# A change to a kernel

A Trainium2 kernel in raw Bass. Each change is traced through the code before it is run; then its result is given, and at the end why.

## The inputs

From the reference program:

~~~python
kernel_name = 'mk_macaron_d1_jaxref_r8_b4f904'
~~~

The reference program's inputs, by name, type and shape:

~~~text
L0_attn_u: float32 [8, 512, 128]
L0_attn_WA: float32 [128, 128]
L0_attn_WB: float32 [128, 128]
L0_attn_WAf: float32 [128, 128]
L0_attn_WBf: float32 [128, 128]
L0_attn_w1: float32 [1, 128]
L0_attn_w2: float32 [1, 128]
L0_attn_b: float32 [1]
L0_attn_Wc: float32 [1, 128]
L0_ffn_centroids: float32 [64, 128]
L0_ffn_expert_biases: float32 [64]
L0_ffn_Ws_up: float32 [128, 64]
L0_ffn_Ws_down: float32 [64, 128]
L0_ffn_W_up: float32 [64, 128, 64]
L0_ffn_W_down: float32 [64, 64, 128]
~~~

## The kernel

This version passes the check below. Parts that the changes do not touch are left out, as marked.

~~~python
from contextlib import ExitStack
import concourse.bass as bass
from concourse import mybir
B, T, D = 8, 512, 128
E, F, TOPK = 64, 64, 8
P = 128
NB = T // P
R = P // E
# ... lines 9 to 17 stand in the diff
NPIECE = 4
JP = NJ // NPIECE
LN_EPS = 1e-5
# ... lines 21 to 66 stand in the diff
def build(nc, x, ident_in, cent_t, ebias, ws_up, ws_down, w_up, w_down, wb, wb_t, wbf, wbf_t, w1, w2, b_in, out):
    fp32, fp32r = mybir.dt.float32, mybir.dt.float32r
    ALU, ACT, AX = mybir.AluOpType, mybir.ActivationFunctionType, mybir.AxisListType
    ctx = ExitStack()
    with ctx:
        def sb(name, shape, dt=fp32):
            return ctx.enter_context(nc.sbuf_tensor(name, shape, dt))
        def sem(name):
            return ctx.enter_context(nc.semaphore(name))
        wu_raw, wd_raw = sb("wu_raw", [P, NJ, P]), sb("wd_raw", [P, NJ, P])
        wu_hi, wu_lo = sb("wu_hi", [P, NJ, P], fp32r), sb("wu_lo", [P, NJ, P], fp32r)
        wd_hi, wd_lo = sb("wd_hi", [P, NJ, P], fp32r), sb("wd_lo", [P, NJ, P], fp32r)
        SU, SDL, SDH = 0, 3 * F, 3 * F + D
        CE = SDH + D
        A1, A2 = CE + E, CE + E + AW
        I1, I2 = A2 + AW, A2 + 2 * AW
        SW = I2 + AW
        sm_raw = sb("sm_raw", [P, SW])
        sm_hi, sm_lo = sb("sm_hi", [P, SW], fp32r), sb("sm_lo", [P, SW], fp32r)
        wb_sb, wbf_sb = sb("wb_sb", [P, P]), sb("wbf_sb", [P, P])
        ident = sb("ident", [P, P])
        bias_b = sb("bias_b", [P, E])
        b_col, b_half = sb("b_col", [P, 1]), sb("b_half", [P, 1])
        neg_half = sb("neg_half", [P, NB])
# ... lines 91 to 98 stand in the diff
        normed = [sb(f"normed{k}", [P, NB, D]) for k in range(3)]
        xu, t1 = sb("xu", [P, NB, D]), sb("t1", [P, NB, D])
        y_sb = sb("y_sb", [P, T])
        stats = [sb(f"stats{k}", [P, NB, 6]) for k in range(3)]
        mv = [sb(f"mv{k}", [P, NB, 2]) for k in range(3)]
        var_eps = [sb(f"var_eps{k}", [P, NB]) for k in range(3)]
        rstd = [sb(f"rstd{k}", [P, NB]) for k in range(3)]
        th, gamma = sb("th", [P, NB]), sb("gamma", [P, NB])
        u_hi, u_lo = sb("u_hi", [P, T + 2], fp32r), sb("u_lo", [P, T + 2], fp32r)
        e0_hi, e0_lo = sb("e0_hi", [P, P], fp32r), sb("e0_lo", [P, P], fp32r)
        e1_hi, e1_lo = sb("e1_hi", [P, P], fp32r), sb("e1_lo", [P, P], fp32r)
        sig, biased, taken = sb("sig", [P, NB, E]), sb("biased", [P, NB, E]), sb("taken", [P, NB, E])
        top = sb("top", [P, NB, TOPK])
# ... lines 112 to 118 stand in the diff
        side0_rows = side0.rearrange("p (n d) -> p n d", n=NB)
        small_in = [sem(f"small_in{i}") for i in range(3)]
        wu_in, wd_in = [sem(f"wu_in{i}") for i in range(NPIECE)], [sem(f"wd_in{i}") for i in range(NPIECE)]
        consts_set, v_done, sm_hi_done, sm_lo_done = (sem(s) for s in ("consts_set", "v_done", "sm_hi_done", "sm_lo_done"))
        v_copied, half_b_done = sem("v_copied"), sem("half_b_done")
        w_hi_done, w_lo_done = sem("w_hi_done"), sem("w_lo_done")
        up_done, silu_done, gate_done, hi_done = (sem(s) for s in ("up_done", "silu_done", "gate_done", "hi_done"))
        lo_done = [sem("lo_done_vector"), sem("lo_done_pool")]
        down_done, y_copied, y_turned = sem("down_done"), sem("y_copied"), sem("y_turned")
        x_in_done, x_res_done, out_stored = sem("x_in_done"), sem("x_res_done"), sem("out_stored")
        stat_done, mv_done = [sem(f"stat_done{k}") for k in range(3)], [sem(f"mv_done{k}") for k in range(3)]
        eps_done, rstd_done = [sem(f"eps_done{k}") for k in range(3)], [sem(f"rstd_done{k}") for k in range(3)]
        norm_done = [sem(f"norm_done{k}") for k in range(3)]
        def pair(name):
            return [sem(f"{name}{q}") for q in range(2)]
        x_turned, x_hi_done, x_lo_done, aff_done = pair("x_turned"), pair("x_hi_done"), pair("x_lo_done"), pair("aff_done")
        sig_done, bias_done, top_done, taken_done = pair("sig_done"), pair("bias_done"), pair("top_done"), pair("taken_done")
        sel_done, sum_done, sum_eps_done, inv_done = pair("sel_done"), pair("sum_done"), pair("sum_eps_done"), pair("inv_done")
        dup_done, cw_turned, cw_done = pair("dup_done"), pair("cw_turned"), pair("cw_done")
        x1_done, xu_done, u_turned, u_hi_done, u_lo_done = (sem(s) for s in ("x1_done", "xu_done", "u_turned", "u_hi_done", "u_lo_done"))
        att_done, tanh_done, gamma_done, t1_done = (sem(s) for s in ("att_done", "tanh_done", "gamma_done", "t1_done"))
        x2_done, kept_done, out_done = sem("x2_done"), sem("kept_done"), sem("out_done")
# ... lines 141 to 153 stand in the diff
            eng.wait_ge(s, value)
            eng.sem_inc(held, 1)
        def rows(ap, n):
            return ap[:, n * P:(n + 1) * P]
        block = ctx.enter_context(nc.Block())
        @block.sync
        def _(sp):
            def rows_of(dram, c):
                return dram[bass.ds(c, 1), :, :].rearrange("o (n p) d -> p (o n) d", p=P)
            def load_x(c, wait=True):
                if wait:
                    sp.wait_ge(norm_done[0], c)
                sp.dma_start(x_in[:, :, :], rows_of(x, c)).then_inc(x_in_done, 16)
            def load_res(c, wait=True):
                if wait:
                    sp.wait_ge(x1_done, c)
                sp.dma_start(x_res[:, :, :], rows_of(x, c)).then_inc(x_res_done, 16)
            def store(c):
                sp.wait_ge(out_done, c + 1)
                sp.dma_start(rows_of(out, c), out_sb[:, :, :]).then_inc(out_stored, 16)
            load_x(0, wait=False)
            sp.dma_start(sm_raw[:, CE:CE + E], cent_t).then_inc(small_in[0], 16)
            sp.dma_start(ident[:, :], ident_in).then_inc(small_in[0], 16)
            sp.dma_start(bias_b[:, :], ebias.partition_broadcast(P)).then_inc(small_in[0], 16)
            for i in range(NPIECE):
                js = slice(i * JP, (i + 1) * JP)
# ... lines 180 to 183 left out
            load_res(1)
            with sp.Fori(2, B - 1) as c:
                load_x(c + 1)
                store(c - 2)
                sp.wait_ge(out_stored, 16 * (c - 1))
                load_res(c)
            store(B - 3)
            sp.wait_ge(out_stored, 16 * (B - 2))
            load_res(B - 1)
            store(B - 2)
            store(B - 1)
            sp.wait_ge(out_stored, 16 * B)
        @block.gpsimd
        def _(pool):
            def rstd_of(k, c):
                hold(pool, mv_done[k], c + 1)
                nc.gpsimd.tensor_scalar_add(var_eps[k][:, :], mv[k][:, :, 1], LN_EPS).then_inc(eps_done[k], 1)
                pool.wait_ge(eps_done[k], c + 1)
                nc.gpsimd.tensor_tensor(rstd[k][:, :], var_eps[k][:, :], neg_half[:, :], ALU.pow).then_inc(rstd_done[k], 1)
            def spread(q, n):
                pool.wait_ge(inv_done[q], n + 1)
                nc.gpsimd.tensor_tensor(
# ... lines 206 to 224 stand in the diff
                    if ph.at.get("gamma") == t:
                        hold(pool, tanh_done, ph.mid + 1)
                        nc.gpsimd.tensor_scalar(gamma[:, :], th[:, :], 0.5, 0.5, ALU.mult, ALU.add).then_inc(gamma_done, 1)
                    if ph.at.get("keep") == t:
                        if ph.post is not None:
                            pool.wait_ge(out_done, ph.post + 1)
                        hold(pool, x2_done, ph.keep + 1)
                        nc.gpsimd.tensor_copy(x2_kept[:, :, :], x2[:, :, :]).then_inc(kept_done, 1)
                    if ph.at.get("cw") == t:
                        spread(1 - ph.q, ph.prep[0])
# ... lines 235 to 240 stand in the diff
        def _(act):
            def x_high(q, n):
                act.wait_ge(x_turned[q], n + 1)
# ... lines 244 to 274 stand in the diff
                nc.scalar.copy(e0_hi[:, 0:1], side1[:, 0:1])
                nc.scalar.copy(e1_hi[:, P - 1:P], side1[:, T - 1:T]).then_inc(u_hi_done, 1)
            def phase(ph):
# ... lines 278 to 289 stand in the diff
                        sigmoid(1 - ph.q, ph.prep[0])
                    if ph.at.get("cw_copy") == t:
                        cw_copy(1 - ph.q, ph.prep[0])
                    if ph.at.get("u_hi") == t:
                        u_high(ph.mid)
                    if ph.at.get("tanh") == t:
                        act.wait_ge(att_done, ph.mid + 1)
                        nc.scalar.activation(th[:, :].unsqueeze(2), att[:, :, D:D + 1], ACT.Tanh, bias=b_half[:, :],
                                             scale=0.5).then_inc(tanh_done, 1)
            def split_high(hi, raw, arrived, i):
                js = slice(i * JP, (i + 1) * JP)
                act.wait_ge(arrived[i], 16)
                nc.scalar.copy(hi[:, js, :], raw[:, js, :]).then_inc(w_hi_done, 1)
            act.dma_start(sm_raw[:, SU + F:SU + 2 * F], ws_up).then_inc(small_in[1], 16)
            act.dma_start(sm_raw[0:F, SDL:SDL + D], ws_down).then_inc(small_in[1], 16)
            act.dma_start(sm_raw[F:P, SDH:SDH + D], ws_down).then_inc(small_in[1], 16)
            act.dma_start(sm_raw[:, A1:A1 + D], wb_t).then_inc(small_in[1], 16)
            act.dma_start(sm_raw[:, A2:A2 + D], wbf_t).then_inc(small_in[1], 16)
            act.dma_start(sm_raw[:, I1:I1 + D], ident_in).then_inc(small_in[1], 16)
            act.dma_start(sm_raw[:, I2:I2 + D], ident_in).then_inc(small_in[1], 16)
            act.wait_ge(consts_set, 1)
            act.dma_start(sm_raw[:, I1 + D:I1 + D + 1], w1).then_inc(small_in[2], 16)
            act.dma_start(sm_raw[:, I2 + D:I2 + D + 1], w2).then_inc(small_in[2], 16)
            act.dma_start(wb_sb[:, :], wb).then_inc(small_in[2], 16)
            act.dma_start(wbf_sb[:, :], wbf).then_inc(small_in[2], 16)
            act.dma_start(b_col[:, :], b_in.partition_broadcast(P)).then_inc(small_in[2], 16)
            for i in range(NPIECE):
                js = slice(i * JP, (i + 1) * JP)
                act.dma_start(wd_raw[:, js, :], w_down[:, js, :]).then_inc(wd_in[i], 16)
            act.wait_ge(small_in[0], 48)
            nc.scalar.copy(sm_hi[:, CE:CE + E], sm_raw[:, CE:CE + E]).then_inc(sm_hi_done, 1)
            x_high(0, 0)
            sigmoid(0, 0)
            for i in range(NPIECE):
                split_high(wu_hi, wu_raw, wu_in, i)
            act.wait_ge(v_copied, 2)
            nc.scalar.copy(sm_hi[:, 0:CE], sm_raw[:, 0:CE])
# ... lines 327 to 360 stand in the diff
                for m in range(NB):
                    last = nc.vector.max(top[:, m, :], biased[:, m, :])
                last.then_inc(top_done[q], 1)
            def take_top(q, n):
                hold(dve, top_done[q], n + 1)
                for m in range(NB):
                    last = nc.vector.match_replace(taken[:, m, :], top[:, m, :], biased[:, m, :], TAKEN)
                last.then_inc(taken_done[q], 1)
            def select(q, n):
                dve.wait_ge(taken_done[q], n + 1)
                nc.vector.scalar_tensor_tensor(w_sel[:, :, :], taken[:, :, :], TAKEN, sig[:, :, :],
                                               ALU.is_equal, ALU.mult).then_inc(sel_done[q], 1)
            def sum_up(q, n):
                dve.wait_ge(sel_done[q], n + 1)
                nc.vector.reduce_sum(w_sum[:, :], w_sel[:, :, :], axis=AX.X).then_inc(sum_done[q], 1)
            def add_eps(q, n):
                dve.wait_ge(sum_done[q], n + 1)
                nc.vector.tensor_scalar_add(w_eps[:, :], w_sum[:, :], SUM_EPS).then_inc(sum_eps_done[q], 1)
            def invert(q, n):
# ... lines 380 to 395 stand in the diff
                dve.wait_ge(w_hi_done, n)
                nc.vector.tensor_tensor(lo[:, js, :], raw[:, js, :], hi[:, js, :].bitcast(fp32),
                                        ALU.subtract).then_inc(w_lo_done, 1)
            def u_low(c):
                dve.wait_ge(u_hi_done, c + 1)
                for lo, hi, a, b, s in ((u_lo, u_hi, 1, T, 1), (e0_lo, e0_hi, 0, 1, 0), (e1_lo, e1_hi, P - 1, P, T - 1)):
                    last = nc.vector.tensor_tensor(lo[:, a:b], side1[:, s:s + b - a], hi[:, a:b].bitcast(fp32), ALU.subtract)
                last.then_inc(u_lo_done, 1)
            def last_sum(p, c):
                dve.wait_ge(y_turned, p)
                dve.wait_ge(kept_done, c + 1)
                nc.vector.scalar_tensor_tensor(out_sb[:, :, :], side0_rows, 0.5, x2_kept[:, :, :],
                                               ALU.mult, ALU.add).then_inc(out_done, 1)
            def phase(ph):
                q = 1 - ph.q
# ... lines 411 to 431 stand in the diff
                            step(q, n)
                    if ph.at.get("x1") == t:
                        dve.wait_ge(y_turned, ph.p)
# ... lines 435 to 461 stand in the diff
            nc.vector.memset(sm_raw[:, SU + 2 * F:SU + 3 * F], 0.0)
            nc.vector.memset(sm_raw[F:P, SDL:SDL + D], 0.0)
            nc.vector.memset(sm_raw[0:F, SDH:SDH + D], 0.0)
            nc.vector.memset(sm_raw[:, I1 + D:I1 + AW], 0.0)
            nc.vector.memset(sm_raw[:, I2 + D:I2 + AW], 0.0)
            for edge in (u_hi, u_lo):
                nc.vector.memset(edge[:, 0:1].bitcast(fp32), 0.0)
                nc.vector.memset(edge[:, T:T + 2].bitcast(fp32), 0.0)
            for edge in (e0_hi, e0_lo, e1_hi, e1_lo):
                last = nc.vector.memset(edge[:, :].bitcast(fp32), 0.0)
            last.then_inc(consts_set, 1)
# ... lines 473 to 478 stand in the diff
            x_low(0, 0)
            add_bias(0, 0)
            find_top(0, 0)
            take_top(0, 0)
            select(0, 0)
# ... lines 484 to 489 stand in the diff
            nc.vector.tensor_scalar_mul(b_half[:, :], b_col[:, :], 0.5).then_inc(half_b_done, 1)
            dve.wait_ge(v_done, 1)
            nc.vector.tensor_copy(sm_raw[:, A1 + D:A1 + AW], side0[:, 256:258]).then_inc(v_copied, 1)
            nc.vector.tensor_copy(sm_raw[:, A2 + D:A2 + AW], side0[:, 258:260]).then_inc(v_copied, 1)
            dve.wait_ge(sm_hi_done, 2)
            nc.vector.tensor_tensor(sm_lo[:, 0:CE], sm_raw[:, 0:CE], sm_hi[:, 0:CE].bitcast(fp32), ALU.subtract)
            nc.vector.tensor_tensor(sm_lo[:, A1:SW], sm_raw[:, A1:SW], sm_hi[:, A1:SW].bitcast(fp32),
                                    ALU.subtract).then_inc(sm_lo_done, 1)
            over_phases(dve, phase)
            dve.wait_ge(out_stored, 16 * (B - 1))
            last_sum(2 * B, B - 1)
        @block.tensor
        def _(pe):
            def split_product(o, a, b, start, stop):
                nc.tensor.matmul(o, a[0], b[0], start=start, stop=False)
                nc.tensor.matmul(o, a[0], b[1], start=False, stop=False)
                return nc.tensor.matmul(o, a[1], b[0], start=False, stop=stop)
            def small(a, b):
                return sm_hi[:, a:b], sm_lo[:, a:b]
            def turn(dst, src):
                for n in range(NB):
                    last = nc.tensor.transpose(rows(dst, n), src(n), ident[:, :])
                return last
            def turn_x(q, n, k, c):
                pe.wait_ge(norm_done[k], c + 1)
                turn(side1, lambda m: normed[k][:, m, :]).then_inc(x_turned[q], 1)
# ... lines 516 to 527 stand in the diff
            def attention(c):
                pe.wait_ge(u_lo_done, c + 1)
                for m in range(NB):
                    o, a = att[:, m, 0:AW], m * P
                    edge = m in (0, NB - 1)
                    split_product(o, (u_hi[:, a:a + P], u_lo[:, a:a + P]), small(A1, A1 + AW), True, False)
                    last = split_product(o, (u_hi[:, a + 1:a + 1 + P], u_lo[:, a + 1:a + 1 + P]),
                                         small(A2, A2 + AW), False, not edge)
                    if m == 0:
                        last = split_product(o, (e0_hi[:, :], e0_lo[:, :]), small(I1, I1 + AW), False, True)
                    if m == NB - 1:
# ... lines 539 to 545 stand in the diff
                    for h in range(2):
                        s, a = SU + F * (1 - h), h * HT
# ... lines 548 to 567 stand in the diff
                q = 1 - ph.q
# ... lines 569 to 617 stand in the diff
            for t in range(SLOTS - LAG, NT):
                down_product(Phase(2 * B - 1, 1, {}), t)
            pe.wait_ge(out_done, B - 1)
            turn_y(2 * B)
def kernel(L0_attn_u, L0_attn_WA, L0_attn_WB, L0_attn_WAf, L0_attn_WBf, L0_attn_w1, L0_attn_w2, L0_attn_b, L0_attn_Wc,
           L0_ffn_centroids, L0_ffn_expert_biases, L0_ffn_Ws_up, L0_ffn_Ws_down, L0_ffn_W_up, L0_ffn_W_down):
    import numpy as np
    import concourse.bacc as bacc
    from concourse.bass_utils import run_bass_kernel_spmd
    def lay(a):
        return np.ascontiguousarray(a)
    WB, WBf = np.asarray(L0_attn_WB), np.asarray(L0_attn_WBf)
    w_up = np.asarray(L0_ffn_W_up).reshape(E, D, NJ, R).transpose(1, 2, 0, 3).reshape(D, NJ, P)
    w_down = np.asarray(L0_ffn_W_down).reshape(E, NJ, R, D).transpose(0, 2, 1, 3).reshape(P, NJ, D)
    arrays = {
        "x": lay(L0_attn_u), "ident": np.eye(P, dtype=np.float32), "cent_t": lay(np.asarray(L0_ffn_centroids).T),
        "ebias": lay(L0_ffn_expert_biases), "ws_up": lay(L0_ffn_Ws_up), "ws_down": lay(L0_ffn_Ws_down),
        "w_up": lay(w_up), "w_down": lay(w_down), "wb": lay(WB), "wb_t": lay(WB.T), "wbf": lay(WBf), "wbf_t": lay(WBf.T),
        "w1": lay(np.asarray(L0_attn_w1).reshape(D, 1)), "w2": lay(np.asarray(L0_attn_w2).reshape(D, 1)),
        "b": lay(L0_attn_b),
    }
    nc = bacc.Bacc("TRN2", target_bir_lowering=False, num_devices=1)
    args = [nc.dram_tensor(f"in_{k}", a.shape, mybir.dt.from_np(a.dtype), kind="ExternalInput").ap() for k, a in arrays.items()]
    out = nc.dram_tensor("out_0", (B, T, D), mybir.dt.float32, kind="ExternalOutput").ap()
    build(nc, *args, out)
    r = run_bass_kernel_spmd(nc, [{f"in_{k}": a for k, a in arrays.items()}], core_ids=[0])
    return r.results[0]["out_0"]
~~~

## The check

Each version is built for the chip and then run in the instruction-level simulator with its race detector on. The run must end, and the outputs must be finite and agree with the reference within bounds. A version can fail by a data race, a semaphore race, a deadlock, NaN or inf, wrong values, a read of memory that it has not written, or a refusal by the build. The simulator fills memory that was never written with NaN and refuses most reads of bytes that still belong to an earlier tile. The race detector takes semaphore waits and drains, with what follows from them, as order. Queue order serves between TensorE's matmuls and transposes, except in the row-tile case below; on another engine it does not order a compute instruction's write after an earlier compute instruction's read, whatever the distance. It also counts as data races, when nothing orders them, two engines on one PSUM bank and 32-partition quadrant, reads included; two matmuls from different row tiles of one tiling mode into one bank and quadrant; and two Pool instructions in which different Q7 cores both read or both write the same 16 partitions, the cores being counted from each operand's start partition. A wait on an engine's compute instruction covers its earlier compute instructions. Most reads of SBUF or PSUM bytes last written under another tensor's name are refused, padding included.

## Change 1, to the kernel above

~~~diff
--- before.py
+++ after.py
@@ -9,9 +9,11 @@
 NJ = F // R
 NT = NJ + 1
 HT = T // 2
-SLOTS = NT + 1
-RING = 4
-LAG = 5
+RING = 5
+SLOTS = -(-NT // RING) * RING
+LAG = RING + 1
+GRING = LAG + 1
+ORING = 4
 NLOW = (NT // 2 + 1, NT // 2)
 AW = D + 2
 AS = 256
@@ -21,46 +23,46 @@
 SUM_EPS = 1e-8
 TAKEN = -3.0e38
 class Phase:
-    def __init__(self, p, q, at, prep=None, norm0=None, mid=None, norm2=None, keep=None, post=None, first=False):
+    def __init__(self, p, q, at, prep=None, norm0=None, mid=None, norm2=None, keep=None, post=None, first=False, use=None):
         self.p, self.q, self.at, self.first = p, q, at, first
+        self.use = p // 2 if isinstance(p, int) else use
+        self.steady_a, self.steady_b = prep is not None and post is not None, prep is not None and mid is not None and norm2 is None
         self.prep, self.norm0, self.mid, self.norm2, self.keep, self.post = prep, norm0, mid, norm2, keep, post
 PREP = ("x_t", "x_hi", "x_lo", "aff", "sig", "bias", "max", "take", "gate", "sum", "eps", "inv", "cw", "cw_t", "cw_copy")
-MID = ("y_t", "x1", "u_stat", "u_aggr", "u_rstd", "u_norm", "xu", "u_t", "u_hi", "u_lo",
+MID = ("y_t", "x1", "stat1", "aggr1", "rstd1", "norm1", "xu", "u_t", "u_hi", "u_lo",
        "attn", "tanh", "gamma", "t1", "x2")
-def slots(names, tiles):
-    return dict(zip(names, tiles))
-AT_FIRST = {
-    **slots(("stat0", "aggr0", "rstd0", "norm0"), (1, 3, 4, 6)),
-    **slots(PREP, (9, 10, 11, 14, 15, 16, 17, 18, 19, 20, 21, 22, 23, 26, 27)),
+NORM0, NORM2 = ("stat0", "aggr0", "rstd0", "norm0"), ("stat2", "aggr2", "rstd2", "norm2")
+def places(names, at):
+    return dict(zip(names, at))
+AT_FIRST = places(PREP, (2, 3, 4, 8, 9, 10, 12, 14, 16, 18, 20, 21, 22, 25, 26))
+AT_MID_PREP = {
+    "y": 3,
+    **places(MID, (5, 6, (7, 8), 9, 9, (10, 11), 12, 13, 14, 14, 16, 17, 17, 17, (18, 19))),
+    **places(NORM2, ((20, 20), 21, 21, (22, 22))),
+    **places(PREP, (24, 24, 25, 27, 28, 28, 29, 29, 30, 30, 31, 31, 31, 33, 34)),
 }
-AT_MID_PREP = {
-    "y": 5,
-    **slots(MID, (6, 7, 8, 9, 9, 10, 11, 12, 13, 14, 15, 16, 16, 17, 17)),
-    **slots(("stat2", "aggr2", "rstd2", "norm2"), (18, 19, 19, 20)),
-    **slots(PREP, (22, 23, 23, 25, 26, 26, 27, 27, 28, 28, 29, 29, 29, 31, 32)),
-}
-AT_SECOND = {**AT_MID_PREP, "keep": 24, **slots(("stat0", "aggr0", "rstd0", "norm0"), (24, 25, 30, 32))}
+AT_SECOND = {**AT_MID_PREP, "keep": 24, **places(NORM0, ((0, 2), 3, 3, (4, 5)))}
 AT_STEADY_A = {
-    "y": 5, "aggr2": 0, "rstd2": 1, "norm2": 3, "y_t": 6, "out": 7,
-    **slots(PREP, (8, 9, 10, 13, 14, 15, 16, 17, 18, 19, 20, 21, 21, 24, 25)),
-    "keep": 11, **slots(("stat0", "aggr0", "rstd0", "norm0"), (23, 25, 26, 29)),
+    "y": 3, "y_t": 6, "out": 8, **places(NORM2[1:], (0, 1, (2, 4))),
+    **places(PREP, (7, 8, 10, 13, 14, 16, 18, 20, 22, 24, 26, 27, 28, 31, 32)),
+    "keep": 11, **places(NORM0, ((12, 14), 16, 17, (28, 30))),
 }
 AT_STEADY_B = {
-    "y": 5,
-    **slots(PREP, (1, 2, 3, 6, 7, 8, 9, 10, 11, 12, 14, 15, 15, 18, 19)),
-    **slots(MID, (12, 13, 14, 16, 17, 19, 20, 22, 23, 24, 27, 28, 28, 29, 31)),
-    "stat2": 33,
+    "y": 3,
+    **places(PREP, (1, 2, 4, 8, 9, 10, 14, 15, 17, 19, 20, 21, 22, 25, 26)),
+    **places(MID, (6, 8, (10, 12), 13, 14, (16, 18), 19, 21, 22, 24, 28, 29, 30, 30, (32, 33))),
+    "stat2": (34, 34),
 }
-AT_LAST = {"y": 5, "y_t": 6, "out": 7, "keep": 9}
+AT_LAST = {"y": 3, "y_t": 6, "out": 8, "keep": 9}
 def over_phases(eng, phase):
-    phase(Phase(0, 0, AT_FIRST, norm0=1, prep=(0, 0, 1), first=True))
+    phase(Phase(0, 0, AT_FIRST, prep=(0, 0, 1), first=True))
     phase(Phase(1, 1, AT_SECOND, mid=0, norm2=0, prep=(1, 2, 0), keep=0, norm0=2))
     phase(Phase(2, 0, AT_STEADY_B, prep=(1, 0, 2), mid=1))
     with eng.Fori(2, B - 1) as c:
-        phase(Phase(2 * c - 1, 1, AT_STEADY_A, norm2=c - 1, post=c - 2, prep=(c, 2, c - 1), keep=c - 1, norm0=c + 1))
-        phase(Phase(2 * c, 0, AT_STEADY_B, prep=(c, 0, c + 1), mid=c))
+        phase(Phase(2 * c - 1, 1, AT_STEADY_A, norm2=c - 1, post=c - 2, prep=(c, 2, c - 1), keep=c - 1, norm0=c + 1, use=c - 1))
+        phase(Phase(2 * c, 0, AT_STEADY_B, prep=(c, 0, c + 1), mid=c, use=c))
     c = B - 1
-    at = {k: v for k, v in AT_STEADY_A.items() if k not in ("stat0", "aggr0", "rstd0", "norm0")}
+    at = {k: v for k, v in AT_STEADY_A.items() if k not in NORM0}
     phase(Phase(2 * c - 1, 1, at, norm2=c - 1, post=c - 2, prep=(c, 2, c - 1), keep=c - 1))
     phase(Phase(2 * c, 0, AT_MID_PREP, mid=c, norm2=c, prep=(c, 2, c)))
     phase(Phase(2 * c + 1, 1, AT_LAST, post=c - 1, keep=c))
@@ -91,8 +93,8 @@
         x_hi = [sb(f"x_hi{q}", [P, T], fp32r) for q in range(2)]
         x_lo = [sb(f"x_lo{q}", [P, T], fp32r) for q in range(2)]
         cw = [sb(f"cw{q}", [P, T]) for q in range(2)]
-        gated = sb("gated", [P, RING // 2, T])
-        g_hi, g_lo = sb("g_hi", [P, RING, T], fp32r), sb("g_lo", [P, RING, T], fp32r)
+        gated = sb("gated", [P, ORING, T])
+        g_hi, g_lo = sb("g_hi", [P, GRING, T], fp32r), sb("g_lo", [P, GRING, T], fp32r)
         x_in, x_res = sb("x_in", [P, NB, D]), sb("x_res", [P, NB, D])
         x1, x2, x2_kept = sb("x1", [P, NB, D]), sb("x2", [P, NB, D]), sb("x2_kept", [P, NB, D])
         out_sb = sb("out_sb", [P, NB, D])
@@ -112,7 +114,7 @@
         w_sel, w_dup = sb("w_sel", [P, NB, E]), sb("w_dup", [P, NB, E, R])
         w_sum, w_eps, w_inv = sb("w_sum", [P, NB]), sb("w_eps", [P, NB]), sb("w_inv", [P, NB])
         up = [ctx.enter_context(nc.psum_tensor(f"up{i}", [P, T], fp32)) for i in range(RING)]
-        y_ps = [ctx.enter_context(nc.psum_tensor(f"y{q}", [P, T], fp32)) for q in range(2)]
+        y_ps = ctx.enter_context(nc.psum_tensor("y_ps", [P, T], fp32))
         side = ctx.enter_context(nc.psum_tensor("side", [P, 2 * T], fp32))
         side0, side1 = side[:, 0:T], side[:, T:2 * T]
         att = side[:, :].rearrange("p (n c) -> p n c", c=AS)
@@ -141,13 +143,15 @@
         held, power_set = sem("held"), sem("power_set")
         norm_from = [x_in, x1, x2]
         norm_from_done = [None, x1_done, x2_done]
-        def ring(q, t):
-            return (SLOTS * q + t) % RING
-        def before(q, t):
-            return (0, q, t) if t >= 0 else (1, 1 - q, t + SLOTS)
+        def before(t):
+            return (0, t) if t >= 0 else (1, t + SLOTS)
         def low_count(ph, t):
-            back, _, t = before(ph.q, t)
+            back, t = before(t)
             return NLOW[t % 2] * (ph.p - back) + t // 2 + 1
+        def halves(ph, name, t):
+            at = ph.at.get(name, ())
+            blocks = [n for h, a in enumerate(at) if a == t for n in range(h * NB // 2, (h + 1) * NB // 2)]
+            return blocks, bool(blocks) and blocks[-1] == NB - 1
         def width(t):
             return T if t < NJ else HT
         def hold(eng, s, value):
@@ -206,19 +210,17 @@
                     w_dup[:, :, :, :], w_sel[:, :, :].unsqueeze(3).to_broadcast([P, NB, E, R]),
                     w_inv[:, :].unsqueeze(2).unsqueeze(3).to_broadcast([P, NB, E, R]), ALU.mult).then_inc(dup_done[q], 1)
             def low_part(ph, t):
-                i = ring(ph.q, t)
+                i = t % GRING
                 pool.wait_ge(hi_done, NT * ph.p + t + 1)
-                nc.gpsimd.tensor_tensor(g_lo[:, i, :], gated[:, i // 2, :], g_hi[:, i, :].bitcast(fp32),
+                nc.gpsimd.tensor_tensor(g_lo[:, i, :], gated[:, t // 2 % ORING, :], g_hi[:, i, :].bitcast(fp32),
                                         ALU.subtract).then_inc(lo_done[1], 1)
             def phase(ph):
                 for t in range(SLOTS):
-                    if (t - 1) % 2 and t > 0:
+                    if (t - 1) % 2 and 0 < t <= NT:
                         low_part(ph, t - 1)
-                    for k, c in ((0, ph.norm0), (2, ph.norm2)):
+                    for k, c in ((0, ph.norm0), (1, ph.mid), (2, ph.norm2)):
                         if ph.at.get(f"rstd{k}") == t:
                             rstd_of(k, c)
-                    if ph.at.get("u_rstd") == t:
-                        rstd_of(1, ph.mid)
                     if ph.at.get("xu") == t:
                         pool.wait_ge(norm_done[1], ph.mid + 1)
                         nc.gpsimd.tensor_tensor(xu[:, :, :], x1[:, :, :], normed[1][:, :, :], ALU.add).then_inc(xu_done, 1)
@@ -235,6 +237,7 @@
             nc.gpsimd.memset(neg_half[:, :], -0.5).then_inc(power_set, 1)
             pool.wait_ge(power_set, 1)
             rstd_of(0, 0)
+            rstd_of(0, 1)
             spread(0, 0)
             over_phases(pool, phase)
         @block.scalar
@@ -244,31 +247,27 @@
                 nc.scalar.copy(x_hi[q][:, :], side1).then_inc(x_hi_done[q], 1)
             def sigmoid(q, n):
                 act.wait_ge(aff_done[q], n + 1)
-                nc.scalar.activation(sig[:, :, :], side0[:, 0:NB * E].rearrange("p (n e) -> p n e", n=NB),
+                nc.scalar.activation(sig[:, :, :], side1[:, 0:NB * E].rearrange("p (n e) -> p n e", n=NB),
                                      ACT.Sigmoid).then_inc(sig_done[q], 1)
             def cw_copy(q, n):
                 act.wait_ge(cw_turned[q], n + 1)
-                nc.scalar.copy(cw[q][:, :], side1).then_inc(cw_done[q], 1)
-            def down_count(ph, t):
-                return NT * ph.p + t + 1 if t >= 0 else NT * ph.p + min(t + 2, 0)
+                nc.scalar.copy(cw[q][:, :], side0).then_inc(cw_done[q], 1)
             def silu(ph, t):
-                q, i, w = ph.q, ring(ph.q, t), width(t)
+                i, w = t % RING, width(t)
                 act.wait_ge(up_done, NT * ph.p + t + 1)
                 nc.scalar.activation(up[i][:, 0:w], up[i][:, 0:w], ACT.Silu).then_inc(silu_done, 1)
             def high_part(ph, t):
-                i, w = ring(ph.q, t), width(t)
+                w = width(t)
                 if t < NJ:
                     act.wait_ge(gate_done, NJ * ph.p + t + 1)
                 else:
                     act.wait_ge(silu_done, NT * ph.p + t + 1)
-                if not (ph.first and t < RING):
-                    act.wait_ge(down_done, down_count(ph, t - RING))
-                src = gated[:, i // 2, 0:w] if t % 2 else up[i][:, 0:w]
-                nc.scalar.copy(g_hi[:, i, 0:w], src).then_inc(hi_done, 1)
-            def y_copy(p, q):
+                src = gated[:, t // 2 % ORING, 0:w] if t % 2 else up[t % RING][:, 0:w]
+                nc.scalar.copy(g_hi[:, t % GRING, 0:w], src).then_inc(hi_done, 1)
+            def y_copy(p):
                 act.wait_ge(down_done, NT * p)
                 act.wait_ge(y_turned, p - 1)
-                nc.scalar.copy(y_sb[:, :], y_ps[q][:, :]).then_inc(y_copied, 1)
+                nc.scalar.copy(y_sb[:, :], y_ps[:, :]).then_inc(y_copied, 1)
             def u_high(c):
                 act.wait_ge(u_turned, c + 1)
                 nc.scalar.copy(u_hi[:, 1:T], side1[:, 1:T])
@@ -278,12 +277,12 @@
                 for t in range(SLOTS):
                     if t < NT:
                         silu(ph, t)
-                    if t > 0:
+                    if 0 < t <= NT:
                         high_part(ph, t - 1)
-                    if ph.first and t % JP == 2 and t < NJ:
+                    if ph.first and t % JP == 1 and t < NJ:
                         split_high(wd_hi, wd_raw, wd_in, t // JP)
                     if ph.at.get("y") == t:
-                        y_copy(ph.p, 1 - ph.q)
+                        y_copy(ph.p)
                     if ph.at.get("x_hi") == t:
                         x_high(1 - ph.q, ph.prep[0])
                     if ph.at.get("sig") == t:
@@ -327,34 +326,36 @@
             nc.scalar.copy(sm_hi[:, A1:SW], sm_raw[:, A1:SW]).then_inc(sm_hi_done, 1)
             cw_copy(0, 0)
             over_phases(act, phase)
-            y_copy(2 * B, 1)
+            y_copy(2 * B)
         @block.vector
         def _(dve):
-            def stat(k, c):
+            def stat(k, c, blocks=range(NB), last=True):
                 if k == 0:
                     dve.wait_ge(x_in_done, 16 * (c + 1))
                 else:
                     dve.wait_ge(norm_from_done[k], c + 1)
-                for n in range(NB):
-                    last = nc.vector.bn_stats(stats[k][:, n, :], norm_from[k][:, n, :])
-                last.then_inc(stat_done[k], 1)
+                for n in blocks:
+                    made = nc.vector.bn_stats(stats[k][:, n, :], norm_from[k][:, n, :])
+                if last:
+                    made.then_inc(stat_done[k], 1)
             def aggr(k, c):
                 hold(dve, stat_done[k], c + 1)
                 for n in range(NB):
                     last = nc.vector.bn_aggr(mv[k][:, n, :], stats[k][:, n, :])
                 last.then_inc(mv_done[k], 1)
-            def norm(k, c):
+            def norm(k, c, blocks=range(NB), last=True):
                 dve.wait_ge(rstd_done[k], c + 1)
-                for n in range(NB):
-                    last = nc.vector.tensor_scalar(normed[k][:, n, :], norm_from[k][:, n, :], mv[k][:, n, 0:1],
+                for n in blocks:
+                    made = nc.vector.tensor_scalar(normed[k][:, n, :], norm_from[k][:, n, :], mv[k][:, n, 0:1],
                                                    rstd[k][:, n:n + 1], ALU.subtract, ALU.mult)
-                last.then_inc(norm_done[k], 1)
+                if last:
+                    made.then_inc(norm_done[k], 1)
             def x_low(q, n):
                 dve.wait_ge(x_hi_done[q], n + 1)
                 nc.vector.tensor_tensor(x_lo[q][:, :], side1, x_hi[q][:, :].bitcast(fp32), ALU.subtract).then_inc(x_lo_done[q], 1)
             def add_bias(q, n):
                 dve.wait_ge(sig_done[q], n + 1)
-                nc.vector.tensor_tensor(biased[:, :, :], side0[:, 0:NB * E].rearrange("p (n e) -> p n e", n=NB),
+                nc.vector.tensor_tensor(biased[:, :, :], side1[:, 0:NB * E].rearrange("p (n e) -> p n e", n=NB),
                                         bias_b[:, :].unsqueeze(1).to_broadcast([P, NB, E]), ALU.add).then_inc(bias_done[q], 1)
             def find_top(q, n):
                 hold(dve, bias_done[q], n + 1)
@@ -380,16 +381,14 @@
                 dve.wait_ge(sum_eps_done[q], n + 1)
                 nc.vector.reciprocal(w_inv[:, :], w_eps[:, :]).then_inc(inv_done[q], 1)
             def gate(ph, t):
-                i = ring(ph.q, t)
+                i = t % RING
                 dve.wait_ge(silu_done, NT * ph.p + t + 1)
-                if t % 2 and not (ph.first and t < RING):
-                    dve.wait_ge(lo_done[1], low_count(ph, t - RING))
-                nc.vector.tensor_tensor(gated[:, i // 2, :] if t % 2 else up[i][:, :], up[i][:, :], cw[ph.q][:, :],
+                nc.vector.tensor_tensor(gated[:, t // 2 % ORING, :] if t % 2 else up[i][:, :], up[i][:, :], cw[ph.q][:, :],
                                         ALU.mult).then_inc(gate_done, 1)
             def low_part(ph, t):
-                i, w = ring(ph.q, t), width(t)
+                i, w = t % GRING, width(t)
                 dve.wait_ge(hi_done, NT * ph.p + t + 1)
-                nc.vector.tensor_tensor(g_lo[:, i, 0:w], up[i][:, 0:w], g_hi[:, i, 0:w].bitcast(fp32),
+                nc.vector.tensor_tensor(g_lo[:, i, 0:w], up[t % RING][:, 0:w], g_hi[:, i, 0:w].bitcast(fp32),
                                         ALU.subtract).then_inc(lo_done[0], 1)
             def split_low(lo, raw, hi, i, n):
                 js = slice(i * JP, (i + 1) * JP)
@@ -411,21 +410,22 @@
                 n = ph.prep[0] if ph.prep else None
                 for t in range(SLOTS):
                     if t == 0:
-                        use = ph.p // 2 if isinstance(ph.p, int) else (ph.p - ph.q) // 2
-                        dve.wait_ge(cw_done[ph.q], use + 1)
+                        dve.wait_ge(cw_done[ph.q], ph.use + 1)
                     if t < NJ:
                         gate(ph, t)
-                    if t % 2:
+                    if t % 2 and t <= NT:
                         low_part(ph, t - 1)
-                    if ph.first and t % JP == 3 and t < NJ:
+                    if ph.first and t % JP == 2 and t < NJ:
                         split_low(wd_lo, wd_raw, wd_hi, t // JP, NPIECE + t // JP + 1)
-                    for k, c in ((0, ph.norm0), (2, ph.norm2 if ph.norm2 is not None else ph.mid)):
-                        if ph.at.get(f"stat{k}") == t:
-                            stat(k, c)
+                    for k, c in ((0, ph.norm0), (1, ph.mid), (2, ph.norm2 if ph.norm2 is not None else ph.mid)):
+                        blocks, last = halves(ph, f"stat{k}", t)
+                        if blocks:
+                            stat(k, c, blocks, last)
                         if ph.at.get(f"aggr{k}") == t:
                             aggr(k, c)
-                        if ph.at.get(f"norm{k}") == t:
-                            norm(k, c)
+                        blocks, last = halves(ph, f"norm{k}", t)
+                        if blocks:
+                            norm(k, c, blocks, last)
                     for name, step in (("x_lo", x_low), ("bias", add_bias), ("max", find_top), ("take", take_top),
                                        ("gate", select), ("sum", sum_up), ("eps", add_eps), ("inv", invert)):
                         if ph.at.get(name) == t:
@@ -435,27 +435,23 @@
                         dve.wait_ge(x_res_done, 16 * (ph.mid + 1))
                         nc.vector.scalar_tensor_tensor(x1[:, :, :], side0_rows, 0.5, x_res[:, :, :],
                                                        ALU.mult, ALU.add).then_inc(x1_done, 1)
-                    if ph.at.get("u_stat") == t:
-                        stat(1, ph.mid)
-                    if ph.at.get("u_aggr") == t:
-                        aggr(1, ph.mid)
-                    if ph.at.get("u_norm") == t:
-                        norm(1, ph.mid)
                     if ph.at.get("u_lo") == t:
                         u_low(ph.mid)
                     if ph.at.get("t1") == t:
                         dve.wait_ge(tanh_done, ph.mid + 1)
                         nc.vector.tensor_tensor(t1[:, :, :], att[:, :, 0:D], normed[1][:, :, :],
                                                 ALU.subtract).then_inc(t1_done, 1)
-                    if ph.at.get("x2") == t:
+                    blocks, last = halves(ph, "x2", t)
+                    if blocks:
                         dve.wait_ge(t1_done, ph.mid + 1)
                         dve.wait_ge(gamma_done, ph.mid + 1)
                         dve.wait_ge(xu_done, ph.mid + 1)
                         dve.wait_ge(kept_done, ph.mid)
-                        for m in range(NB):
-                            last = nc.vector.scalar_tensor_tensor(x2[:, m, :], t1[:, m, :], gamma[:, m:m + 1], xu[:, m, :],
+                        for m in blocks:
+                            made = nc.vector.scalar_tensor_tensor(x2[:, m, :], t1[:, m, :], gamma[:, m:m + 1], xu[:, m, :],
                                                                   ALU.mult, ALU.add)
-                        last.then_inc(x2_done, 1)
+                        if last:
+                            made.then_inc(x2_done, 1)
                     if ph.at.get("out") == t:
                         last_sum(ph.p, ph.post)
             nc.vector.memset(sm_raw[:, SU:SU + F], 0.0)
@@ -473,6 +469,8 @@
             stat(0, 0)
             aggr(0, 0)
             norm(0, 0)
+            stat(0, 1)
+            aggr(0, 1)
             dve.wait_ge(sm_hi_done, 1)
             nc.vector.tensor_tensor(sm_lo[:, CE:CE + E], sm_raw[:, CE:CE + E], sm_hi[:, CE:CE + E].bitcast(fp32),
                                     ALU.subtract).then_inc(sm_lo_done, 1)
@@ -484,6 +482,8 @@
             sum_up(0, 0)
             add_eps(0, 0)
             invert(0, 0)
+            dve.wait_ge(x_turned[0], 1)
+            norm(0, 1)
             for i in range(NPIECE):
                 split_low(wu_lo, wu_raw, wu_hi, i, i + 1)
             dve.wait_ge(small_in[2], 80)
@@ -516,12 +516,12 @@
             def affinities(q, n):
                 pe.wait_ge(x_lo_done[q], n + 1)
                 for m in range(NB):
-                    last = split_product(side0[:, m * E:(m + 1) * E], (rows(x_hi[q], m), rows(x_lo[q], m)),
+                    last = split_product(side1[:, m * E:(m + 1) * E], (rows(x_hi[q], m), rows(x_lo[q], m)),
                                          small(CE, CE + E), True, True)
                 last.then_inc(aff_done[q], 1)
             def turn_cw(q, n):
                 pe.wait_ge(dup_done[q], n + 1)
-                turn(side1, lambda m: w_dup[:, m, :, :].rearrange("p e r -> p (e r)")).then_inc(cw_turned[q], 1)
+                turn(side0, lambda m: w_dup[:, m, :, :].rearrange("p e r -> p (e r)")).then_inc(cw_turned[q], 1)
             def turn_y(p):
                 pe.wait_ge(y_copied, p)
                 turn(side0, lambda m: rows(y_sb, m)).then_inc(y_turned, 1)
@@ -539,7 +539,7 @@
                         last = split_product(o, (e1_hi[:, :], e1_lo[:, :]), small(I2, I2 + AW), False, True)
                 last.then_inc(att_done, 1)
             def up_product(ph, t):
-                q, o = ph.q, up[ring(ph.q, t)]
+                q, o = ph.q, up[t % RING]
                 if t < NJ:
                     last = split_product(o[:, :], (wu_hi[:, t, :], wu_lo[:, t, :]), (x_hi[q][:, :], x_lo[q][:, :]), True, True)
                 else:
@@ -548,20 +548,21 @@
                         last = split_product(o[:, 0:HT], small(s, s + P), (x_hi[q][:, a:a + HT], x_lo[q][:, a:a + HT]), h == 0, h == 1)
                 last.then_inc(up_done, 1)
             def down_product(ph, t):
-                pe.wait_ge(lo_done[t % 2], low_count(ph, t))
-                _, q, t = before(ph.q, t)
-                i, w = ring(q, t), width(t)
+                made, t = low_count(ph, t), before(t)[1]
+                pe.wait_ge(lo_done[t % 2], made)
+                i, w = t % GRING, width(t)
                 g = (g_hi[:, i, 0:w], g_lo[:, i, 0:w])
                 if t < NJ:
-                    last = split_product(y_ps[q][:, :], (wd_hi[:, t, :], wd_lo[:, t, :]), g, t == 0, False)
+                    last = split_product(y_ps[:, :], (wd_hi[:, t, :], wd_lo[:, t, :]), g, t == 0, False)
                 else:
                     for h in range(2):
                         s, a = (SDL, SDH)[h], h * HT
-                        last = split_product(y_ps[q][:, a:a + HT], small(s, s + D), g, False, h == 1)
+                        last = split_product(y_ps[:, a:a + HT], small(s, s + D), g, False, h == 1)
                 last.then_inc(down_done, 1)
             def free_bank(ph, t):
-                if before(ph.q, t)[2] % 2:
-                    pe.wait_ge(gate_done, NJ * ph.p + t + 1 if t >= 0 else NJ * ph.p + t + 2)
+                back, tile = before(t)
+                if tile % 2:
+                    pe.wait_ge(gate_done, NJ * (ph.p - back) + tile + 1)
                 else:
                     pe.wait_ge(lo_done[0], low_count(ph, t))
             def phase(ph):
@@ -569,49 +570,51 @@
                 for t in range(SLOTS):
                     if ph.first and t % JP == LAG and t < NJ:
                         pe.wait_ge(w_lo_done, NPIECE + t // JP + 1)
-                    if t != LAG - 1 and not (ph.first and t < LAG):
+                    if before(t - LAG)[1] < NT and not (ph.first and t < LAG):
+                        if t == LAG:
+                            pe.wait_ge(y_copied, ph.p)
                         down_product(ph, t - LAG)
                     if ph.first and t < NJ and t % JP == 0:
                         pe.wait_ge(w_lo_done, t // JP + 1)
                     if t == 0:
-                        use = ph.p // 2 if isinstance(ph.p, int) else (ph.p - ph.q) // 2
-                        pe.wait_ge(x_lo_done[ph.q], use + 1)
-                    if t != RING - 1 and t < NT and not (ph.first and t < RING):
+                        pe.wait_ge(x_lo_done[ph.q], ph.use + 1)
+                    if t < NT and before(t - RING)[1] < NT and not (ph.first and t < RING):
                         free_bank(ph, t - RING)
                     if t < NT:
                         up_product(ph, t)
                     if ph.at.get("x_t") == t:
-                        if ph.mid is None or ph.norm2 is None:
-                            prev = ph.prep[0] if ph.q else ph.prep[0]
-                            pe.wait_ge(cw_done[ph.q], (prev if ph.q else prev) + (0 if ph.q else 1))
                         turn_x(q, *ph.prep)
                     if ph.at.get("aff") == t:
-                        if ph.post is not None:
-                            pe.wait_ge(out_done, ph.post + 1)
                         affinities(q, ph.prep[0])
                     if ph.at.get("y_t") == t:
-                        if ph.mid is not None and ph.norm2 is None:
-                            pe.wait_ge(bias_done[q], ph.prep[0] + 1)
+                        if ph.steady_a:
+                            pe.wait_ge(t1_done, ph.norm2 + 1)
+                        else:
+                            pe.wait_ge(cw_done[ph.q], ph.use + 1)
                         turn_y(ph.p)
                     if ph.at.get("cw_t") == t:
+                        if ph.steady_a:
+                            pe.wait_ge(out_done, ph.post + 1)
+                        if ph.first:
+                            pe.wait_ge(cw_done[0], 1)
                         turn_cw(q, ph.prep[0])
                     if ph.at.get("u_t") == t:
-                        if ph.norm2 is None:
-                            pe.wait_ge(cw_done[q], ph.prep[0] + 1)
-                        else:
-                            pe.wait_ge(cw_done[ph.q], ph.p // 2 + 1)
+                        if ph.steady_b:
+                            pe.wait_ge(bias_done[q], ph.prep[0] + 1)
                         pe.wait_ge(norm_done[1], ph.mid + 1)
                         turn(side1, lambda m: normed[1][:, m, :]).then_inc(u_turned, 1)
                     if ph.at.get("attn") == t:
+                        if ph.steady_b:
+                            pe.wait_ge(cw_done[q], ph.prep[0] + 1)
                         attention(ph.mid)
             pe.wait_ge(small_in[0], 48)
             turn_x(0, 0, 0, 0)
             pe.wait_ge(sm_lo_done, 1)
             affinities(0, 0)
             pe.wait_ge(small_in[2], 80)
-            pe.wait_ge(bias_done[0], 1)
             nc.tensor.matmul(side0[:, 256:258], wb_sb[:, :], sm_raw[:, I1 + D:I1 + AW], start=True, stop=True)
             nc.tensor.matmul(side0[:, 258:260], wbf_sb[:, :], sm_raw[:, I2 + D:I2 + AW], start=True, stop=True).then_inc(v_done, 1)
+            pe.wait_ge(v_copied, 2)
             turn_cw(0, 0)
             pe.wait_ge(sm_lo_done, 2)
             over_phases(pe, phase)
~~~

### Trace

1. Hunks in order.
- Constants: RING=5, SLOTS=35, LAG=6, GRING=7, ORING=4.
- Phase tables: halves as tuples, a `use` field, `steady_a`/`steady_b`; norm0 leaves phase 0.
- SBUF: `gated` 4 slots, `g_hi`/`g_lo` 7. PSUM: five `up`, one `y_ps`, `side` two banks.
- Helpers `before`, `low_count`, `halves`.
- Pool: `low_part` indices, `rstd1` in the loop, extra `rstd_of(0, 1)`.
- ACT: sigmoid reads side1, `cw_copy` reads side0; the `down_done` wait in `high_part` goes.
- DVE: halved stat/norm/x2, `add_bias` on side1, the `lo_done[1]` wait in `gate` goes, prologue norm of batch 1.
- PE: affinities on side1, `turn_cw` on side0, new waits for side banks, `y_copied` at t==LAG.

2. Space. R=2, NJ=32, NT=33. PSUM: 5+1+2 = 8 banks of 2 KiB, exactly all of them. SBUF grows by 12288 for `g_*` and 4096 for `gated`. The visible buffers come to about 199 KB per partition (weights 98304, sm 12384, g 28672, the rest about 60 KB), against about 212992 bytes that the Trainium skill's SBUF page calls usable. Over 13 KB is spare.

3. Up banks. Tile t uses bank t%5, and 35 is a multiple of 5. Slot t calls `free_bank(ph, t - RING)`; slots 0,1,2 wait on tiles 30,31,32 of the last phase. Slots 3 and 4 map to 33 and 34 and skip the wait. Are tiles 28 and 29, the true last users of banks 3 and 4, free? Slot 2 waited `lo_done[0]` through tile 32, which is 17*p in total; tile 28's low part and gate 29 are earlier on DVE. Covered. Odd tiles need only gate: `high_part` then reads `gated`, not `up`.

4. `g_hi` without its `down_done` wait. `high_part(t-1)` runs on ACT after `silu(t)`, which waits `up_done` for tile t. PE issued `down_product(ph, t-6)` before that product, so down(t-6) is complete. The overwritten slot (t-1)%7 last held t-8. At slot 33 there is no silu, but up 32 covers down 26, and tile 32 replaces 25. At the wrap, tile 0 replaces 28 and up(1) covers tile 30; tile 4 replaces 32, finished at slot 3. Downs waited on `lo_done`, so the Pool and DVE reads of `g_hi` are ordered too.

5. `gated` without its wait. Odd tile t replaces t-8. `gate` waits `silu_done`(t), behind up(t), behind down(t-6), which waited `lo_done[1]` through t-6. ACT's read at slot t-7 precedes silu(t). At the wrap, parity flips because 35 is odd: tile 1 replaces 25, and down 29 at slot 0 waited on `lo_done[1]`. Tile 7 replaces 31, and down 31 stands at slot 2.

6. Counts. Even lows happen at odd slots 1..33: 17. Pool lows happen at 2..32: 16. NLOW=(17,16). Down slots 4 and 5 map to 33, 34 and are skipped; the tail runs 29..32 after the phase's 0..28. In phase 0, wd waits at t=6,14,22,30 ask for 5..8, and the DVE splits stand at 2,10,18,26.

7. One `y_ps`. Down 32 of the previous phase is at slot 3; `y_copy` at ACT slot 3 waits `down_done` NT*p. Tile 0 at slot 6 waits `y_copied` ≥ p. In phase 1 that is 1, in phase 0 it is 0. `y_copy` asks `y_turned` p-1, already met. No cycle, and no bank overlap.

8. Prologue. Does `stat(0, 1)` overwrite live data? `load_x(1)` waits `norm_done[0]`≥1, so x_in and mv are free; stats is free because norm(0,0) waited rstd, behind mv_done. Pool's second rstd waits `mv_done`≥2, which covers norm(0,0). `norm(0,1)` would overwrite what PE transposes; `dve.wait_ge(x_turned[0], 1)` stops it. Exactly where `load_x(1)` stands among lines 180 to 183 is not shown; it must precede `load_res(1)`, and its only wait is satisfied by norm(0,0). PE writes v into side0 while DVE adds bias from side1: separate banks. `v_copied` then guards `turn_cw`.

9. Phase 0 and phase 1 side banks. x_t at 2 rewrites side1 after bias(0), which precedes dup_done of the already issued `turn_cw`. cw_t at 25 waits `cw_done[0]`≥1. Phase 1: y_t at 5 waits `cw_done[1]`≥1, x1 reads side0, u_t writes side1 after bias of phase 0 (through cw_t's dup_done). Attention at 16 takes both banks after u_lo, with x1 earlier on DVE. x_t at 24 waits `norm_done[2]`, after t1. Closed by the DVE wait, which covers its earlier instructions.

10. Phase 2, steady B, mid=1. x_t at 1: bias of phase 1 preceded dup. y_t at 6: `cw_done[0]`≥2, reached by the copy with n=1. u_t at 21: `bias_done[1]`≥2, reached with n=1. cw_t at 25: its dup follows inv at DVE slot 21, after x1 at 8. Attention at 28: u_lo and `cw_done[1]`≥2. Tanh precedes t1 by `tanh_done`, sigmoid precedes bias by `sig_done`; so in these two pairs ACT and DVE do not read one side bank together.

11. Phase 3, steady A, c=2. y_t at 6 waits `t1_done`≥2, the attention's last side0 reader. x_t at 7 waits norm2. `out` reads side0 at 8; cw_t at 31 waits `out_done`≥1. Phase 4: `use`=2, `cw_done[0]`≥3: prologue, phases 1 and 3 supply three. Phase 3's `use`=1 asks `cw_done[1]`≥2: phases 0 and 2.

12. The tail. Phase 14: cw_done[0]≥8, n=7 came in phase 13; x2 asks kept 7, given in phase 13. Phase 15 has no prep, so y_t waits `cw_done[1]`≥8, produced in phase 14. The PE wait `out_done`≥7 frees side0 for `turn_y(16)`.

13. Halves. `(20,20)` yields blocks 0..3 with one increment; (12,14) increments only at 14, and a wait on that covers the first half. stat2 at 34 precedes aggr2 at slot 0 of the next phase. Every stat, norm and x2 table entry is a tuple, every aggr and rstd an int. norm0 in phase 1 at 4 and 5 writes normed[0]; its reader in phase 0 finished before `x_low` there.

14. Deadlock. PE at slot b needs DVE only to about b-4 and Pool to b-5; each placed step waits on an earlier or equal slot: norm1 at 11 before u_t 13, inv 31 before spread 31 before cw_t 33 before copy 34, then gate(0) of the next phase. SP reaches `load_x(3)` after x1_done≥1, ahead of stat(0,3) in phase 3. No circle appears.

15. No fault found. The riskiest access is the `g_hi` write without its wait, closed by `act.wait_ge(up_done, NT * ph.p + t + 1)` behind the lagged down product. The forecast is a pass; the remainder lies in the unshown SP lines and the many-phase schedule.

Verdict before the run: it passes the check (chance of passing: 88 in 100).

### Result

The version passed the check.

## Why change 1 passed

A near version failed with a data race:

~~~text
RaceCondition: Single-core race (core 0)
READ(g_hi) without proper synchronization with prior op WRITE(g_hi) which is Activation instruction #94, but this READ is only synchronized with Activation instructions through #92.
Prior Instruction I-740 : ACT TensorCopy wait:S[gate_done]>=30 out=[dt.float32r@g_hi_set+512:[[3584, 128], [1, 512]]] in=[dt.float32@gated_set+1024:[[2048, 128], [1, 512]]]  update:S[hi_done]++1
[cut]
~~~

From that version to this one:

~~~diff
--- before.py
+++ after.py
@@ -549,6 +549,6 @@
                 last.then_inc(up_done, 1)
             def down_product(ph, t):
-                pe.wait_ge(lo_done[t % 2], low_count(ph, t))
-                t = before(t)[1]
+                made, t = low_count(ph, t), before(t)[1]
+                pe.wait_ge(lo_done[t % 2], made)
                 i, w = t % GRING, width(t)
                 g = (g_hi[:, i, 0:w], g_lo[:, i, 0:w])
~~~

The tile behind slot `t - LAG` wraps through `before(t)`, which adds `SLOTS`. `SLOTS` is now 35, an odd number, so wrapping changes the tile's parity. Slot 0 of phase 1 calls `down_product(ph, -6)`, which means tile 29. `low_count` gives 16*0 + 14 + 1 = 15, a count for the odd tiles' semaphore.

The passing version maps `t` first and then runs `pe.wait_ge(lo_done[t % 2], made)`. That is `lo_done[1]` >= 15, the low part of tile 29, which itself waited on `hi_done` for 29's high copy.

The near version indexed `lo_done` with the unmapped -6 and so waited on `lo_done[0]` >= 15. That is tile 28's low part, which covers ACT only through 28's high copy.

The message fits. Instruction #94 waits `gate_done` >= 30 (tile 29), writes `g_hi` at element 512 (slot 29 % 7 = 1) and reads `gated` at 1024 (slot 14 % 4 = 2). The read is ordered only through #92, likely 28's copy. The message does not name the reader; likely it is the PE matmul of tile 29.

The deciding rule, from the check and the message, is that a read needs a wait or an explicit drain that covers its producer. The count and the semaphore must belong to the same tile.

On a chip. No chip run of this version is shown, and a pass in the simulator leaves that open.

The trace in hindsight. The forecast was right. Step 5 came nearest the deciding point: "parity flips because 35 is odd", with down 29 at slot 0 waiting on `lo_done[1]`. It used this for the reuse of `gated`, not for the read of `g_hi` and `g_lo`. Step 6 recounts 17 and 16 correctly but does not set the semaphore's index beside its count. Step 15 names the `g_hi` write as the riskiest access, while the near version broke the read. Steps 8 and 15 mark the unshown lines 180 to 183; step 14 also leans on unshown loads. The pass settles, for the simulator, the doubts about those loads and the many-phase schedule.

To carry over. When a change makes a wrapped slot count odd, check that every parity-indexed semaphore takes its index from the tile after the wrap, the same tile its count is computed for.
